# A change to a kernel

A Trainium2 kernel in Tile. Each change is traced through the code before it is run; then its result is given, and at the end why.

## The inputs

From the reference program:

~~~python
kernel_name = 'mk_prb_d1_jaxref_r8_6bbae1'
~~~

The reference program's inputs, by name, type and shape:

~~~text
L0_attn_x: float32 [32, 256, 128]
L0_attn_Wq: float32 [128, 128]
L0_attn_Wk: float32 [128, 128]
L0_attn_Wv: float32 [128, 128]
L0_attn_Wo: float32 [128, 128]
L0_ffn_ln1_w: float32 [128]
L0_ffn_ln1_b: float32 [128]
L0_ffn_in_proj_w: float32 [384, 128]
L0_ffn_in_proj_b: float32 [384]
L0_ffn_out_proj_w: float32 [128, 128]
L0_ffn_out_proj_b: float32 [128]
L0_ffn_ln2_w: float32 [128]
L0_ffn_ln2_b: float32 [128]
L0_ffn_router_w: float32 [8, 128]
L0_ffn_w1: float32 [8, 128, 256]
L0_ffn_w2: float32 [8, 256, 128]
~~~

## The kernel

This version passes the check below.

~~~python
import math
from contextlib import ExitStack
import numpy as np
import concourse.bass as bass
import concourse.tile as tile
from concourse import mybir
from concourse._compat import with_exitstack
from concourse.ap import dram_disjoint_views
F32 = mybir.dt.float32
BF16 = mybir.dt.bfloat16
I32 = mybir.dt.int32
AF = mybir.ActivationFunctionType
ALU = mybir.AluOpType
AX = mybir.AxisListType
PSUM = bass.MemoryType.PSUM
P = 128
NB = 32
SEQ = 256
NH, HD = 16, 8
NE, FF = 8, 256
NCHUNK = 16
NTILE = 64
BLK = 256
NBLK = 2 * NTILE * P // BLK + NE - 1
EPS = 1e-5
NEG = -1.0e30
C_ID = 0
C_HALF = C_ID + P
C_M4 = C_HALF + 2
C_CAUSAL = C_M4 + 4
C_IOTA = C_CAUSAL + 32
C_TRI = C_IOTA + NE
C_ONES = C_TRI + P
C_BLK = C_ONES + P
C_BEFORE = C_BLK + NBLK
C_CEN = C_BEFORE + NE * NE
C_ALL = C_CEN + P
def constants():
    c = np.zeros((P, C_ALL), np.float32)
    c[:, C_ID:C_ID + P] = np.eye(P)
    for n in range(NH):
        g, m = n // 2 % 2, n // 4 * 2 + n % 2
        for d in range(HD):
            o = C_CEN + 64 * g + 8 * m + d
            c[8 * n:8 * n + 8, o] -= 1.0 / HD
            c[8 * n + d, o] += 1.0
    p = np.arange(P)
    c[p, C_HALF + (p // 16) % 2] = 1.0
    c[p, C_M4 + (p // 8) % 4] = 1.0
    c[:, C_CAUSAL:C_CAUSAL + 32] = np.where(np.arange(32)[None, :] <= (p % 32)[:, None], 0.0, NEG)
    c[:, C_IOTA:C_IOTA + NE] = np.arange(NE) - NE
    c[:, C_TRI:C_TRI + P] = p[:, None] < p[None, :]
    c[:, C_ONES:C_ONES + P] = 1.0
    c[:, C_BLK:C_BLK + NBLK] = BLK * np.arange(NBLK)
    e = np.arange(NE)
    c[:, C_BEFORE:C_BEFORE + NE * NE] = (e[None, :] < e[:, None]).reshape(1, -1)
    return c
@with_exitstack
def block_kernel(
    ctx: ExitStack,
    tc: tile.TileContext,
    x: bass.AP,
    Wq: bass.AP,
    Wk: bass.AP,
    Wv: bass.AP,
    Wo: bass.AP,
    ln1_w: bass.AP,
    ln1_b: bass.AP,
    in_proj_w: bass.AP,
    in_proj_b: bass.AP,
    out_proj_w: bass.AP,
    out_proj_b: bass.AP,
    ln2_w: bass.AP,
    ln2_b: bass.AP,
    router_w: bass.AP,
    w1: bass.AP,
    w2: bass.AP,
    consts: bass.AP,
    out: bass.AP,
):
    nc = tc.nc
    ctx.enter_context(nc.allow_non_contiguous_dma(reason="vectors over partitions"))
    xv = x.rearrange("s (i k c) e -> i c s k e", c=4, k=4)
    cp = ctx.enter_context(tc.tile_pool(name="cp", bufs=1))
    cst = cp.tile([P, C_CEN], F32, name="cst")
    ident = cst[:, C_ID:C_ID + P]
    half = cst[:, C_HALF:C_HALF + 2]
    iota = cst[:, C_IOTA:C_IOTA + NE]
    znT = cp.tile([P, NCHUNK, 512], F32, name="znT")
    zx = cp.tile([P, NTILE, P], F32, name="zx")
    lg = cp.tile([P, NTILE, NE], F32, name="lg")
    dp = ctx.enter_context(tc.tile_pool(name="dp", bufs=1, space=bass.MemoryType.DRAM))
    resd = dp.tile([NB, SEQ, P], F32, name="resd")
    xsd = dp.tile([NBLK * BLK, P], F32, name="xsd")
    ysd = dp.tile([NBLK * BLK, P], F32, name="ysd")
    vald = dp.tile([NCHUNK, P, 4, 16 * (HD + 1)], F32, name="vald")
    posd = dp.tile([NB, SEQ, 2], I32, name="posd")
    gated = dp.tile([NB, SEQ, 2], F32, name="gated")
    xsd_views = dram_disjoint_views(xsd, 2 * NTILE)
    rnd = dp.tile([SEQ, NB], F32, name="rnd")
    rv = resd.rearrange("s (i k c) e -> i c s k e", c=4, k=4)
    vec = cp.tile([P, 7], F32, name="vec")
    bz = cp.tile([P, 3, 1], F32, name="bz")
    l1w, l1b, l2w, l2b = (vec[:, n:n + 1] for n in range(4))
    bq, bk, bv = (vec[:, n:n + 1] for n in range(4, 7))
    bout = cp.tile([P, P], F32, name="bout")
    identb = cp.tile([P, P], BF16, name="identb")
    causalb = cp.tile([P, 32], BF16, name="causalb")
    bk4 = cp.tile([P, 4], F32, name="bk4")
    mhalf = cp.tile([P, 4, 1], F32, name="mhalf")
    mvall = cp.tile([P, NTILE, 2], F32, name="mvall")
    rsall = cp.tile([P, NTILE, 1], F32, name="rsall")
    rall = cp.tile([P, NTILE], F32, name="rall")
    rpos = cp.tile([P, 2, 2, NB], F32, name="rpos")
    wqkv = cp.tile([P, 3, P], F32, name="wqkv")
    wo = cp.tile([P, P], F32, name="wo")
    inT = cp.tile([P, 2, P], F32, name="inT")
    inV = cp.tile([P, 5, 32], F32, name="inV")
    outX = cp.tile([P, P + NE], F32, name="outX")
    outT, rP = outX[:, 0:P], inV[:, 4, 0:NE]
    rT = cp.tile([P, NE], F32, name="rT")
    rows = cp.tile([P, 3, NE], F32, name="rows")
    bh = ctx.enter_context(tc.tile_pool(name="bh", bufs=2))
    axs = ExitStack()
    ax = axs.enter_context(tc.tile_pool(name="ax", bufs=7))
    def load(i):
        xt = ax.tile([P, 4, P], F32, tag="xt", name=f"xt{i}")
        for c in range(4):
            nc.sync.dma_start(xt[32 * c:32 * c + 32], xv[i, c])
        return xt
    pu = ctx.enter_context(tc.tile_pool(name="pu", bufs=4, space=PSUM))
    pw = ctx.enter_context(tc.tile_pool(name="pw", bufs=4, space=PSUM))
    def bank_u(shape, name):
        return pu.tile(shape, F32, tag="u", name=name)
    def bank_w(shape, name):
        return pw.tile(shape, F32, tag="w", name=name)
    late = znT[:, NCHUNK - 2:NCHUNK].rearrange("p i t -> p (i t)").rearrange("p (n m) -> p n m", m=P)
    ipw, opw, qkw, rw, bvs = late[:, 0:3], late[:, 3], late[:, 4:6], late[0:NE, 6], late[:, 7]
    qkT, ccen, l1bs = zx[:, NTILE - 2:NTILE], zx[:, NTILE - 3], zx[:, NTILE - 4]
    ipb, bT = zx[:, NTILE - 7:NTILE - 4], zx[:, NTILE - 8]
    def loads():
        xts[0] = load(0)
        for n, v in enumerate((ln1_w, ln1_b, ln2_w, ln2_b)):
            nc.scalar.dma_start(vec[:, n:n + 1], v.rearrange("(p o) -> p o", o=1))
        nc.scalar.dma_start(vec[:, 4:7], in_proj_b.rearrange("(t p) -> p t", p=P))
        nc.sync.dma_start(cst, consts[:, 0:C_CEN])
        nc.sync.dma_start(ipw, in_proj_w.rearrange("(t p) e -> p t e", p=P))
        nc.scalar.dma_start(opw, out_proj_w)
        nc.scalar.dma_start(l1bs, ln1_b.partition_broadcast(P))
        nc.scalar.dma_start(rw, router_w)
        nc.scalar.dma_start(bout, out_proj_b.partition_broadcast(P))
        xts[1] = load(1)
        nc.sync.dma_start(qkw[:, 0, :], Wq)
        nc.sync.dma_start(qkw[:, 1, :], Wk)
        xts[2] = load(2)
        nc.sync.dma_start(ccen, consts[:, C_CEN:C_ALL])
        nc.sync.dma_start(wqkv[:, 2, :], Wv)
        nc.sync.dma_start(wo, Wo)
    def set_in():
        pt = bank_u([P, 4, P], "pt0")
        for n in range(3):
            nc.tensor.transpose(pt[:, n, :], ipw[:, n, :], ident)
        nc.tensor.transpose(pt[:, 3, :], opw, ident)
        pr = bank_u([P, NE], "ptr")
        nc.tensor.transpose(pr, rw, ident[0:NE, 0:NE])
        nc.vector.tensor_scalar(inT, pt[:, 0:2, :], l1w, None, ALU.mult)
        nc.vector.memset(inV[:, 4, :], 0.0)
        nc.vector.tensor_scalar(
            inV[:, 0:4, :].rearrange("p j (g d) -> p j g d", g=4),
            pt[:, 2, :].rearrange("p (g j d) -> p j g d", j=4, g=4),
            l1w, None, ALU.mult,
        )
        nc.vector.tensor_copy(rT, pr)
        nc.vector.tensor_scalar(rP, rT, l2w, None, ALU.mult)
        nc.vector.tensor_tensor(ipb, ipw, l1bs.unsqueeze(1).to_broadcast([P, 3, P]), ALU.mult)
        nc.vector.tensor_reduce(bz, ipb, AX.X, ALU.add)
        nc.vector.tensor_tensor(vec[:, 4:7], vec[:, 4:7], bz.rearrange("p n o -> p (n o)"), ALU.add)
        nc.vector.tensor_scalar(bk4, cst[:, C_M4:C_M4 + 4], bk, None, ALU.mult)
        nc.vector.tensor_copy(outT, pt[:, 3, :])
        nc.vector.tensor_copy(bvs, bv.to_broadcast([P, P]))
        pbo = bank_u([P, P], "pbo")
        nc.tensor.matmul(pbo, bvs, outT, start=True, stop=True)
        nc.vector.tensor_tensor(bout, bout, pbo, ALU.add)
    def set_rest():
        pt = bank_w([P, 3, P], "pt1")
        nc.tensor.transpose(pt[:, 0, :], qkw[:, 0, :], ident)
        nc.tensor.transpose(pt[:, 1, :], qkw[:, 1, :], ident)
        nc.tensor.transpose(pt[:, 2, :], bout, ident)
        nc.vector.tensor_copy(qkT, pt[:, 0:2, :])
        nc.vector.tensor_copy(bT, pt[:, 2, :])
        nc.vector.tensor_copy(bvs, l2b.to_broadcast([P, P]))
        pb = bank_w([P, 2, P], "pqkw")
        for n in range(2):
            nc.tensor.matmul(pb[:, n, :], qkT[:, n, :], ccen, start=True, stop=True)
        nc.vector.tensor_copy(wqkv[:, 0:2, :], pb)
        pr = bank_w([P, 4, NE], "prr")
        nc.tensor.matmul(pr[:, 0, :], bT, rP, start=True, stop=True)
        nc.tensor.matmul(pr[:, 1, :], cst[:, C_ONES:C_ONES + P], rP, start=True, stop=True)
        nc.tensor.matmul(pr[:, 2, :], bvs, rT, start=True, stop=True)
        nc.tensor.matmul(pr[:, 3, :], opw, rP, start=True, stop=True)
        nc.vector.tensor_copy(rows, pr[:, 0:3, :])
        nc.vector.tensor_copy(outX[:, P:P + NE], pr[:, 3, :])
    NV, NQ = 3, 2
    vaugs = [bh.tile([P, 2, NH, 32], F32, tag=f"va{n}", name=f"va{n}", bufs=1) for n in range(NV)]
    mts = [bh.tile([P, 2, P], F32, tag=f"mt{n}", name=f"mt{n}", bufs=1) for n in range(2)]
    qkts = [bh.tile([P, 2, 2, 2, 8, 16], F32, tag=f"qk{n}", name=f"qk{n}", bufs=1) for n in range(NQ)]
    def set_second(n):
        if n < NV:
            va = vaugs[n]
            nc.gpsimd.memset(va, 0.0)
            for h in range(2):
                nc.gpsimd.memset(va.rearrange("p i (m h) d -> p (i m) h d", h=2)[:, :, h, 16 + h:17 + h], 1.0)
        if n < 2:
            nc.gpsimd.memset(mts[n], 0.0)
            nc.gpsimd.memset(qkts[n], 0.0)
            for ti in range(2):
                nc.gpsimd.memset(qkts[n][:, ti, 1].rearrange("p g m r -> p (g m) r")[:, :, 9:10], 1.0)
    apools = ExitStack()
    a1 = apools.enter_context(tc.tile_pool(name="a1", bufs=1))
    a2 = apools.enter_context(tc.tile_pool(name="a2", bufs=2))
    vs = [a1.tile([P, 4, 4, 4, HD + 1], F32, tag=f"v{n}", name=f"v{n}") for n in range(2)]
    vbs = [a1.tile([P, 4, 4, 16 * (HD + 1)], F32, tag=f"vb{n}", name=f"vb{n}") for n in range(2)]
    def set_values(n):
        nc.gpsimd.memset(vs[n].rearrange("p j k g d -> p (j k g) d")[:, :, HD:HD + 1], 1.0)
        nc.gpsimd.memset(vbs[n], 0.0)
    NZ = 32
    zero = a1.tile([P, 1, NBLK * BLK // NZ], F32, tag="zero", name="zero")
    xsz = xsd.rearrange("(p r) w -> p (r w)", p=P).rearrange("p (n w) -> p n w", n=NZ)
    def clear(n):
        nc.sync.dma_start(xsz[:, 3 * n:min(3 * n + 3, NZ)], zero.to_broadcast([P, min(3, NZ - 3 * n), NBLK * BLK // NZ]))
    xts, rss, nrm, r2s, mvs, zns, qTs, kbt, scs, prs, pTs, wps, os, oTs, x1s = ({} for _ in range(15))
    def stats(src, tag, i, bufs=2):
        st = a2.tile([P, 4, 6], F32, tag="st", name=f"st{tag}{i}")
        if tag == "c":
            mv, rs = mvall[:, 4 * i:4 * i + 4, :], rsall[:, 4 * i:4 * i + 4, :]
        else:
            mv = a2.tile([P, 4, 2], F32, tag="mv", name=f"mv{i}")
            rs = a2.tile([P, 4, 1], F32, tag="rs", name=f"rs{i}")
        for k in range(4):
            nc.vector.bn_stats(st[:, k, :], src[:, k, :])
            nc.vector.bn_aggr(mv[:, k, :], st[:, k, :])
        nc.gpsimd.tensor_scalar(rs, mv[:, :, 1:2], EPS, None, ALU.add)
        nc.gpsimd.tensor_tensor(rs, rs, mhalf, ALU.pow)
        return mv, rs
    def measure(i):
        mv, rs = stats(xts[i], "a", i)
        nb = a2.tile([P, 4, 1], F32, tag="nb", name=f"nb{i}")
        nc.gpsimd.tensor_tensor(nb, mv[:, :, 0:1], rs, ALU.mult)
        nc.gpsimd.tensor_scalar(nb, nb, -1.0, None, ALU.mult)
        r2 = a2.tile([P, 4, 1], F32, tag="r2", name=f"r2{i}")
        nc.gpsimd.tensor_tensor(r2, rs, rs, ALU.mult)
        nc.gpsimd.tensor_tensor(r2, r2, mv[:, :, 1:2], ALU.mult)
        nc.gpsimd.tensor_scalar(r2, r2, EPS, None, ALU.add)
        nc.gpsimd.tensor_tensor(r2, r2, mhalf, ALU.pow)
        r2s[i] = r2
        nrm[i] = rs, nb, r2
    def invert(i):
        nc.vector.reciprocal(rall[:, 4 * i:4 * i + 4], r2s.pop(i).rearrange("p k o -> p (k o)"))
    def tokens(i):
        return zx[:, 4 * i:4 * i + 4]
    def norms(i):
        rs, nb, r2 = nrm.pop(i)
        for k in range(4):
            nc.scalar.activation(
                tokens(i)[:, k, :], xts[i][:, k, :], AF.Identity, bias=nb[:, k, :], scale=rs[:, k, :]
            )
        zns[i] = a2.tile([P, 4, P], F32, tag="zn", name=f"zn{i}")
        nc.gpsimd.tensor_tensor(zns[i], tokens(i), r2.to_broadcast([P, 4, P]), ALU.mult)
    def transposed(src, tag, i):
        pt = bank_u([P, 4, P], f"pt{tag}{i}")
        for k in range(4):
            nc.tensor.transpose(pt[:, k, :], src[:, k, :], ident)
        return pt.rearrange("p k t -> p (k t)")
    def turn_in(i):
        nc.scalar.copy(znT[:, i, :], transposed(zns.pop(i), "b", i))
        nc.gpsimd.tensor_tensor(tokens(i), tokens(i), bout.unsqueeze(1).to_broadcast([P, 4, P]), ALU.add)
    def project_in(i):
        zT = znT[:, i, :]
        pk = bank_w([P, 512], f"pk{i}")
        nc.tensor.matmul(pk, inT[:, 1, :], zT, start=True, stop=True)
        kb = kbt[i] = a2.tile([P, 4, 512], F32, tag="kb", name=f"kb{i}")
        for j in range(4):
            m = cst[:, C_M4 + j:C_M4 + j + 1]
            nc.scalar.activation(kb[:, j, :], pk, AF.Identity, bias=bk4[:, j:j + 1], scale=m)
        pq = bank_u([P, 512], f"pq{i}")
        nc.tensor.matmul(pq, inT[:, 0, :], zT, start=True, stop=True)
        qTs[i] = a2.tile([P, 512], F32, tag="qT", name=f"qT{i}")
        nc.scalar.activation(qTs[i], pq, AF.Identity, bias=bq, scale=1.0)
        v = vs[i % 2]
        for h in range(2):
            pv = bank_u([P, 5, 2, 32], f"pv{i}_{h}")
            for k in range(2):
                o = (2 * h + k) * P
                nc.tensor.matmul(pv[:, :, k, :], zT[:, o:o + P], inV, start=True, stop=True)
            nc.scalar.copy(
                v[:, :, 2 * h:2 * h + 2].rearrange("p j k g d -> p j (k g) d")[:, :, :, 0:HD],
                pv[:, 0:4].rearrange("p j k (g d) -> p j (k g) d", d=HD),
            )
            t = slice(4 * i + 2 * h, 4 * i + 2 * h + 2)
            nc.vector.tensor_tensor(
                lg[:, t, :], pv[:, 4, :, 0:NE], rall[:, t].unsqueeze(2).to_broadcast([P, 2, NE]), ALU.mult
            )
        nc.sync.dma_start(vald[i], v.rearrange("p j k g d -> p j (k g d)"))
    def spread(i):
        for j in range(4):
            nc.sync.dma_start(
                vbs[i % 2][32 * j:32 * j + 32, j], vald[i].rearrange("(c t) j w -> j t c w", c=4)[j]
            )
    def scores(i):
        qT, kb = qTs.pop(i), kbt.pop(i)
        sc = scs[i] = [bank_w([P, 4, P], f"sc{i}_{g}") for g in range(4)]
        for g in range(4):
            nc.tensor.matmul(
                sc[g].rearrange("p k (j t) -> p (k j) t", t=32),
                identb,
                causalb.unsqueeze(1).to_broadcast([P, 16, 32]),
                start=True,
                stop=True,
            )
        for k in range(4):
            for g in range(4):
                r = 32 * g
                for c in range(4):
                    o = k * P + 32 * c
                    nc.tensor.matmul(
                        sc[g][32 * c:32 * c + 32, k, :],
                        qT[r:r + 32, o:o + 32],
                        kb[r:r + 32, :, o:o + 32],
                        start=False,
                        stop=True,
                        skip_group_check=True,
                    )
        prs[i] = [
            a2.tile([P, 2, 16, 32], F32, tag=f"pr{h}", name=f"pr{i}_{h}", bufs=1) for h in range(2)
        ]
    def lessened(i, g):
        s = scs[i][g].rearrange("p k (j t) -> p (k j) t", t=32)
        mx = a2.tile([P, 16, 1], F32, tag="mx", name=f"mx{i}_{g}")
        nc.vector.tensor_reduce(mx, s, AX.X, ALU.max)
        nc.vector.tensor_tensor(prs[i][g // 2][:, g % 2], s, mx.to_broadcast([P, 16, 32]), ALU.subtract)
    def exponents(i, h):
        nc.scalar.activation(prs[i][h], prs[i][h], AF.Exp, scale=1.0 / math.sqrt(HD))
    def turn_weights(i, g):
        pT = a2.tile([P, 512], F32, tag="pT", name=f"pT{i}_{g}", bufs=5)
        pr = prs[i][g // 2][:, g % 2].rearrange("p (k j) t -> p k (j t)", k=4)
        nc.scalar.copy(pT, transposed(pr, f"p{g}_", i))
        pTs[i, g] = pT
    def weigh(i, h):
        vb = vbs[i % 2].rearrange("p j c (k g d) -> p k c g j d", k=4, g=4)
        po = wps[i, h] = bank_u([P, 2, 4, 4, HD + 1], f"po{i}_{h}")
        for k in range(2):
            for g in range(4):
                for c in range(4):
                    o = (2 * h + k) * P + 32 * c
                    nc.tensor.matmul(
                        po[32 * c:32 * c + 32, k, g],
                        pTs[i, g][:, o:o + 32],
                        vb[:, 2 * h + k, c, g],
                        start=True,
                        stop=True,
                    )
        if h == 1:
            for g in range(4):
                del pTs[i, g]
    def divide(i, h):
        if h == 0:
            os[i] = a2.tile([P, 4, P], F32, tag="o", name=f"o{i}", bufs=1)
        ov = os[i].rearrange("p (h k) (a d) -> p h (k a) d", h=2, d=HD)
        pf = wps.pop((i, h)).rearrange("p k g j d -> p (k g j) d")
        den = a2.tile([P, 32, 1], F32, tag="den", name=f"aden{i}_{h}")
        nc.vector.reciprocal(den, pf[:, :, HD:HD + 1])
        nc.vector.tensor_tensor(ov[:, h], pf[:, :, 0:HD], den.to_broadcast([P, 32, HD]), ALU.mult)
    def turn_out(i):
        oTs[i] = a2.tile([P, 512], F32, tag="oT", name=f"oT{i}", bufs=1)
        nc.scalar.copy(oTs[i], transposed(os.pop(i), "o", i))
    def project_out(i):
        oT = oTs.pop(i)
        x1 = x1s[i] = a2.tile([P, 4, P], F32, tag="x1", name=f"x1{i}")
        for h in range(2):
            px = bank_w([P, 2, P + NE], f"px{i}_{h}")
            for k in range(2):
                o = (2 * h + k) * P
                nc.tensor.matmul(px[:, k, :], oT[:, o:o + P], outX, start=True, stop=True)
            nc.vector.tensor_tensor(
                x1[:, 2 * h:2 * h + 2, :], px[:, :, 0:P], tokens(i)[:, 2 * h:2 * h + 2, :], ALU.add
            )
            l = lg[:, 4 * i + 2 * h:4 * i + 2 * h + 2, :]
            nc.vector.tensor_tensor(l, l, px[:, :, P:P + NE], ALU.add)
        mvs[i], rss[i] = stats(x1, "c", i)
        xt = xts.pop(i)
        nc.gpsimd.tensor_tensor(xt, xt, x1, ALU.add)
        for c in range(4):
            nc.sync.dma_start(rv[i, c], xt[32 * c:32 * c + 32])
    def normalise(i, eng, ks):
        x1, mv, rs = x1s[i], mvs[i], rss[i]
        for k in ks:
            eng.tensor_scalar(
                tokens(i)[:, k, :], x1[:, k, :], mv[:, k, 0:1], rs[:, k, :], ALU.subtract, ALU.mult
            )
    def scale_back():
        pr = bank_u([NTILE, P], "pra")
        nc.tensor.transpose(pr, rall, ident)
        ra = a1.tile([NTILE, P], F32, tag="ra", name="ra")
        nc.vector.tensor_copy(ra, pr)
        nc.sync.dma_start(rnd.rearrange("(n c) s -> n (c s)", c=4), ra)
        nc.sync.dma_start(rpos[:, 0], rnd.rearrange("(i t) s -> t i s", t=P))
        nc.vector.tensor_scalar(rpos[:, 1], rpos[:, 0], 1.0 / math.sqrt(HD - 1), None, ALU.mult)
    def chunk(i):
        return 0 <= i < NCHUNK
    def first_rounds():
        loads()
        nc.vector.memset(mhalf, -0.5)
        measure(0)
        nc.gpsimd.tensor_copy(identb, ident)
        nc.gpsimd.tensor_copy(causalb, cst[:, C_CAUSAL:C_CAUSAL + 32])
        norms(0)
        set_in()
        invert(0)
        measure(1)
        set_values(0)
        for i in range(-2, NCHUNK):
            if chunk(i + 5):
                xts[i + 5] = load(i + 5)
            if 0 <= i < (NZ + 2) // 3:
                clear(i)
            if chunk(i + 2):
                turn_in(i + 2)
            if chunk(i - 1):
                weigh(i - 1, 1)
            if chunk(i):
                lessened(i, 2)
            if chunk(i - 1):
                divide(i - 1, 1)
            if chunk(i):
                lessened(i, 3)
                turn_weights(i, 0)
                turn_weights(i, 1)
                exponents(i, 1)
            if chunk(i - 1):
                turn_out(i - 1)
            if chunk(i + 1):
                spread(i + 1)
            if chunk(i + 2):
                project_in(i + 2)
            if i == NCHUNK - 1:
                gather(0)
                gather(1)
                project(0, 0)
                project_rest(0, 0)
            if chunk(i - 1):
                project_out(i - 1)
            if chunk(i):
                turn_weights(i, 2)
                turn_weights(i, 3)
            if i == -2:
                set_rest()
                set_values(1)
                nc.gpsimd.memset(zero, 0.0)
            if 3 <= i < 3 + NV:
                set_second(i - 3)
            if chunk(i + 3):
                norms(i + 3)
            if chunk(i + 3):
                invert(i + 3)
            if chunk(i + 4):
                measure(i + 4)
            if i == NCHUNK - 1:
                project(0, 1)
                project_rest(0, 1)
            if chunk(i - 1):
                normalise(i - 1, nc.gpsimd, (0, 1))
            if chunk(i + 1):
                scores(i + 1)
            if chunk(i + 1):
                lessened(i + 1, 0)
                lessened(i + 1, 1)
                exponents(i + 1, 0)
            if chunk(i):
                weigh(i, 0)
            if i == NCHUNK - 1:
                turn_qk(0)
            if chunk(i):
                divide(i, 0)
            if chunk(i - 1):
                normalise(i - 1, nc.vector, (2, 3))
            if i == NCHUNK - 3:
                scale_back()
    def last_rounds():
        n = NCHUNK - 1
        weigh(n, 1)
        divide(n, 1)
        yield turn_out(n)
        yield project_out(n)
        yield normalise(n, nc.vector, range(4))
    xs_all = znT.rearrange("p i (b s) -> p (i b) s", s=NB)
    NU = 2 * NB
    pps = {}
    xs, ot, qas, kas, exs, pos, oas, res = {}, {}, {}, {}, {}, {}, {}, {}
    def gather(s):
        xs[s] = bh.tile([P, SEQ], F32, tag="xs", name=f"xs{s}", bufs=2)
        nc.scalar.copy(xs[s], xs_all[:, :, s])
    def fetch_residual(s):
        res[s] = b2.tile([P, 2, P], F32, tag="res", name=f"res{s}", bufs=NB // 2 + 4)
        nc.sync.dma_start(res[s], resd[s].rearrange("(i t) e -> t i e", t=P))
    def project(s, ti):
        pp = bank_w([P, 3, P], f"pp{s}_{ti}")
        nc.tensor.matmul(
            pp.rearrange("p n m -> p (n m)"), xs[s][:, ti * P:(ti + 1) * P],
            wqkv.rearrange("p n m -> p (n m)"), start=True, stop=True,
        )
        sq = bh.tile([P, 32, HD], F32, tag="sq", name=f"sq{s}_{ti}", bufs=1)
        pqk = pp[:, 0:2].rearrange("p n (a d) -> p (n a) d", d=HD)
        nc.scalar.activation(sq, pqk, AF.Square, scale=rpos[:, 1, ti, s:s + 1])
        qk = qkts[s % NQ][:, ti].rearrange("p n g m r -> p (n g m) r")
        nc.scalar.activation(qk[:, :, 0:HD], pqk, AF.Identity, scale=rpos[:, 0, ti, s:s + 1])
        pps[s, ti] = pp, sq
    def project_rest(s, ti):
        pp, sq = pps.pop((s, ti))
        vo = vaugs[s % NV][:, ti].rearrange("p (m h) d -> p m h d", h=2)
        pi = pp[:, 2].rearrange("p (m h d) -> p m h d", h=2, d=HD)
        r = rpos[:, 0, ti, s:s + 1]
        nc.scalar.activation(vo[:, :, 0, 0:8], pi[:, :, 0], AF.Identity, scale=r)
        qk = qkts[s % NQ][:, ti].rearrange("p n g m r -> p (n g m) r")
        nc.vector.tensor_reduce(qk[:, :, HD:HD + 1], sq, AX.X, ALU.add)
        nc.vector.tensor_scalar(vo[:, :, 1, 8:16], pi[:, :, 1], r, None, ALU.mult)
    def turn_qk(u):
        s, g = divmod(u, 2)
        pp = bank_w([P, 2, 2, P], f"pqk{u}")
        for n in range(2):
            for ti in range(2):
                nc.tensor.transpose(
                    pp[:, n, ti, :], qkts[s % NQ][:, ti, n, g].rearrange("p m r -> p (m r)"), ident
                )
        pp = pp.rearrange("p n t m -> p n (t m)")
        qas[u] = qa = bh.tile([P, SEQ], F32, tag="qa", name=f"qa{u}", bufs=4)
        nc.scalar.copy(qa, pp[:, 0, :])
        kas[u] = ka = bh.tile([P, 2, SEQ], F32, tag="ka", name=f"ka{u}", bufs=4)
        nc.scalar.activation(ka[:, 1, :], pp[:, 1, :], AF.Identity, scale=half[:, 1:2])
        nc.vector.tensor_scalar(ka[:, 0, :], pp[:, 1, :], half[:, 0:1], None, ALU.mult)
    def scores_of(t):
        sm, sT = [], []
        for x in range(2 if t >= 0 else 4 if t % 4 == 2 and t < -2 else 2 if t == -2 else 0):
            if t + LEAD + x < 8 * NU:
                y = t + LEAD + x
                sm.append((y, (bank_w if x < 2 else bank_u)([P, 2, SEQ], f"sm{y}")))
        for x in range(2):
            if 0 <= t + x < 8 * NU:
                y = t + x
                sT.append((y, bank_u([P, 2, SEQ], f"sT{y}")))
        for i in range(2):
            for y, sc in sm:
                u, h, r = y // 8, y // 4 % 2, 32 * (y % 4)
                nc.tensor.matmul(
                    sc[:, i, :], qas[u][r:r + 32, i * P:(i + 1) * P], kas[u][r:r + 32, h, :],
                    start=True, stop=True,
                )
            for y, sc in sT:
                u, h, r = y // 8, y // 4 % 2, 32 * (y % 4)
                nc.tensor.matmul(
                    sc[:, i, :], kas[u][r:r + 32, h, i * P:(i + 1) * P], qas[u][r:r + 32, :],
                    start=True, stop=True,
                )
        for y, sc in sm:
            o = 32 * (y % 4) + 16 * (y // 4 % 2) + 9
            nc.vector.tensor_reduce(mts[y // 8 % 2][:, :, o:o + 1], sc, AX.X, ALU.max, negate=True)
        for y, sc in sT:
            exs[y] = b2.tile([P, 2, SEQ], F32, tag="ex", name=f"ex{y}", bufs=10)
            nc.scalar.activation(exs[y], sc, AF.Exp, scale=1.0 / HD)
    def weigh_head(u, h):
        s, g = divmod(u, 2)
        if h == 0:
            pos[u] = bank_u([P, SEQ], f"pav{u}")
        for ti in range(2):
            for j in range(4):
                nc.tensor.matmul(
                    pos[u][32 * j:32 * j + 32, :],
                    vaugs[s % NV][:, ti, 4 * j + 2 * g + h, :],
                    exs[8 * u + 4 * h + j][:, ti, :],
                    start=(h == 0 and ti == 0),
                    stop=(h == 1 and ti == 1),
                )
        if h == 1:
            oas[u] = b2.tile([P, SEQ], F32, tag="oa", name=f"oa{u}")
            nc.scalar.copy(oas[u], pos.pop(u))
    def divide_lessen(u):
        old, new = 0 <= u < NU, 0 <= u + 2 < NU
        pt = bank_u([P, 4, P], f"pt{u}")
        if old:
            oa = oas.pop(u)
            for si in range(2):
                nc.tensor.transpose(pt[:, si, :], oa[:, si * P:(si + 1) * P], ident)
        if new:
            for si in range(2):
                nc.tensor.transpose(pt[:, 2 + si, :], mts[u % 2][:, si, :], ident)
        if old:
            s, g = divmod(u, 2)
            ptv = pt[:, 0:2].rearrange("p i (j r) -> p (i j) r", r=32)
            den = b2.tile([P, 8, 2], F32, tag="den", name=f"den{u}")
            nc.vector.reciprocal(den, ptv[:, :, 16:18])
            if g == 0:
                ot[s] = b2.tile([P, 2, P], F32, tag="ot", name=f"ot{s}")
            nc.vector.tensor_tensor(
                ot[s].rearrange("p i (j g h d) -> p (i j) g h d", g=2, h=2, d=HD)[:, :, g],
                ptv[:, :, 0:16].rearrange("p a (h d) -> p a h d", d=HD),
                den.unsqueeze(3).to_broadcast([P, 8, 2, HD]),
                ALU.mult,
            )
        if new:
            nc.vector.tensor_tensor(
                qas[u + 2], qas[u + 2], pt[:, 2:4].rearrange("p i s -> p (i s)"), ALU.add
            )
    def turn(s):
        pt = bank_u([P, 2, P], f"po{s}")
        o = ot.pop(s)
        for si in range(2):
            nc.tensor.transpose(pt[:, si, :], o[:, si, :], ident)
        oT = b2.tile([P, SEQ], F32, tag="oT", name=f"boT{s}")
        nc.vector.tensor_copy(oT, pt.rearrange("p i s -> p (i s)"))
        return oT
    def close(s, oT):
        py = bank_u([P, 2, P], f"py{s}")
        for i in range(2):
            nc.tensor.matmul(py[:, i, :], oT[:, i * P:(i + 1) * P], wo, start=True, stop=True)
        nc.vector.tensor_tensor(res[s], res[s], py, ALU.add)
        part(s)
    gt = {}
    def r_tile(name, *shape, dt=F32):
        pool = r1 if name in ("gates", "posi", "posb", "gateb", "ebi") else rt
        gt[name] = pool.tile([P, *shape], dt, tag=name, name=name)
        return gt[name]
    all8 = [P, NTILE, NE]
    io = iota.unsqueeze(1).to_broadcast(all8)
    def over8(ap):
        return ap.to_broadcast(all8)
    def first_max(src, m, oh):
        t = gt["t"]
        yield nc.vector.tensor_reduce(m, src, AX.X, ALU.max)
        yield nc.vector.tensor_tensor(t, src, over8(m), ALU.is_equal)
        yield nc.vector.tensor_tensor(t, t, io, ALU.mult)
        yield nc.vector.tensor_reduce(gt["m"], t, AX.X, ALU.min)
        yield nc.vector.tensor_tensor(oh, io, over8(gt["m"]), ALU.is_equal)
    def route():
        m = r_tile("m", NTILE, 1)
        t = r_tile("t", NTILE, NE)
        gates = r_tile("gates", NTILE, 2)
        oh1, oh2 = r_tile("oh1", NTILE, NE), r_tile("oh2", NTILE, NE)
        yield nc.gpsimd.tensor_tensor(
            t, mvall[:, :, 0:1].to_broadcast(all8), rows[:, 1:2, :].to_broadcast(all8), ALU.mult
        )
        yield nc.gpsimd.tensor_tensor(lg, lg, t, ALU.subtract)
        yield nc.gpsimd.tensor_tensor(lg, lg, rows[:, 0:1, :].to_broadcast(all8), ALU.add)
        yield nc.gpsimd.tensor_tensor(lg, lg, rsall.to_broadcast(all8), ALU.mult)
        yield nc.gpsimd.tensor_tensor(lg, lg, rows[:, 2:3, :].to_broadcast(all8), ALU.add)
        yield nc.vector.tensor_reduce(m, lg, AX.X, ALU.max)
        yield nc.vector.tensor_tensor(lg, lg, over8(m), ALU.subtract)
        yield nc.scalar.activation(lg, lg, AF.Exp)
        yield nc.vector.tensor_reduce(m, lg, AX.X, ALU.add)
        yield nc.vector.reciprocal(m, m)
        yield nc.vector.tensor_tensor(lg, lg, over8(m), ALU.mult)
        yield from first_max(lg, gates[:, :, 0:1], oh1)
        yield nc.vector.scalar_tensor_tensor(lg, oh1, -2.0, lg, ALU.mult, ALU.add)
        yield from first_max(lg, gates[:, :, 1:2], oh2)
        a, b = r_tile("cnt0", NTILE, NE), r_tile("cnt1", NTILE, NE)
        yield nc.vector.tensor_tensor(a, oh1, oh2, ALU.add)
        d = 1
        while d < NTILE:
            yield nc.vector.tensor_tensor(b[:, d:], a[:, d:], a[:, 0:NTILE - d], ALU.add)
            yield nc.gpsimd.tensor_copy(b[:, 0:d], a[:, 0:d])
            a, b = b, a
            d *= 2
        pc = bank_w([P, 2, NE], "pc")
        nc.tensor.matmul(pc[:, 0, :], cst[:, C_TRI:C_TRI + P], a[:, NTILE - 1, :], start=True, stop=True)
        nc.tensor.matmul(pc[:, 1, :], cst[:, C_ONES:C_ONES + P], a[:, NTILE - 1, :], start=True, stop=True)
        n8 = r_tile("n8", 2, NE)
        yield nc.vector.tensor_copy(n8, pc)
        cmp1 = r_tile("cmp1", NE, NBLK)
        blks = cst[:, C_BLK:C_BLK + NBLK]
        yield nc.vector.tensor_tensor(
            cmp1,
            n8[:, 1, :].unsqueeze(2).to_broadcast([P, NE, NBLK]),
            blks.unsqueeze(1).to_broadcast([P, NE, NBLK]),
            ALU.is_gt,
        )
        nb = r_tile("nb", NE, 1)
        yield nc.vector.tensor_reduce(nb, cmp1, AX.X, ALU.add)
        yield nc.vector.tensor_scalar(nb, nb, float(BLK), None, ALU.mult)
        cmp2 = r_tile("cmp2", NE, NE)
        before = cst[:, C_BEFORE:C_BEFORE + NE * NE].rearrange("p (a b) -> p a b", b=NE)
        yield nc.vector.tensor_tensor(
            cmp2, before, nb.rearrange("p e o -> p o e").to_broadcast([P, NE, NE]), ALU.mult
        )
        base = r_tile("base", NE, 1)
        yield nc.vector.tensor_reduce(base, cmp2, AX.X, ALU.add)
        yield nc.vector.tensor_tensor(nb, base, nb, ALU.add)
        yield nc.vector.tensor_tensor(
            cmp1.rearrange("p e n -> p (e n)").rearrange("p (n e) -> p n e", e=NE),
            blks.unsqueeze(2).to_broadcast([P, NBLK, NE]),
            nb.rearrange("p e o -> p o e").to_broadcast([P, NBLK, NE]),
            ALU.is_ge,
        )
        eb = r_tile("eb", NBLK, 1)
        yield nc.vector.tensor_reduce(
            eb, cmp1.rearrange("p e n -> p (e n)").rearrange("p (n e) -> p n e", e=NE), AX.X, ALU.add
        )
        ebi = r_tile("ebi", NBLK, 1, dt=I32)
        yield nc.vector.tensor_scalar(ebi, eb, float(NE - 1), None, ALU.min)
        yield nc.vector.tensor_tensor(
            n8[:, 0, :], n8[:, 0, :], base.rearrange("p e o -> p (e o)"), ALU.add
        )
        yield nc.vector.tensor_scalar(n8[:, 0, :], n8[:, 0, :], -1.0, None, ALU.add)
        yield nc.vector.tensor_tensor(a, a, n8[:, 0:1, :].to_broadcast(all8), ALU.add)
        posi = r_tile("posi", NTILE, 2, dt=I32)
        for n, oh in enumerate((oh1, oh2)):
            yield nc.vector.tensor_tensor(oh, oh, a, ALU.mult)
            yield nc.vector.tensor_reduce(m, oh, AX.X, ALU.add)
            yield nc.vector.tensor_copy(posi[:, :, n:n + 1], m)
        fetch_weights()
        for name, dram, src, dt in (("posb", posd, posi, I32), ("gateb", gated, gates, F32)):
            dv = dram.rearrange("s (n c) u -> c s n u", c=4)
            for c in range(4):
                nc.sync.dma_start(dv[c], src[32 * c:32 * c + 32])
            dst = r_tile(name, NB, 2, 2, dt=dt)
            for ti in range(2):
                nc.sync.dma_start(dst[:, :, ti, :], dram[:, ti * P:(ti + 1) * P, :].rearrange("s t u -> t s u"))
        for n in range(2):
            for k in range(NTILE):
                yield nc.gpsimd.indirect_dma_start(
                    xsd_views[n * NTILE + k],
                    bass.IndirectOffsetOnAxis(ap=posi[:, k, n:n + 1], axis=0),
                    zx[:, k, :],
                    None,
                )
    xb, wb, hb, yb = {}, {}, {}, {}
    def fetch_weights():
        wall = r1.tile([P, NE, 2, FF], F32, tag="wall", name="wall")
        nc.sync.dma_start(wall[:, :, 0, :], w1.rearrange("e p f -> p e f"))
        for e in range(NE):
            nc.sync.dma_start(
                wall[:, e, 1, :].rearrange("p (f h) -> p f h", f=2), w2[e].rearrange("(f p) h -> p f h", p=P)
            )
        gt["wall"] = wall
    def fetch(n):
        xb[n] = c2.tile([P, 2, P], F32, tag="xb", name=f"xb{n}", bufs=AHEAD + 1)
        nc.sync.dma_start(xb[n], xsd[n * BLK:(n + 1) * BLK].rearrange("(p j) w -> p j w", j=2))
    def select(n):
        e = nc.vector.value_load(gt["ebi"][0:1, n, :], min_val=0, max_val=NE - 1)
        w = c2.tile([P, 2, FF], F32, tag="w", name=f"w{n}", bufs=4)
        nc.vector.tensor_copy(w, gt["wall"][:, bass.ds(e, 1)].rearrange("p o t f -> p (o t) f"))
        wb[n] = w[:, 0, :], w[:, 1, :].rearrange("p (f h) -> p f h", f=2)
    def enter(n):
        px = bank_u([P, 2, P], f"px{n}")
        for j in range(2):
            nc.tensor.transpose(px[:, j, :], xb[n][:, j, :], ident)
        del xb[n]
        hb[n] = c2.tile([P, BLK], F32, tag="xT", name=f"xT{n}")
        nc.scalar.activation(
            hb[n], px.rearrange("p j t -> p (j t)"), AF.Identity, bias=l2b, scale=l2w
        )
    def hidden(n):
        ph = bank_w([P, 2, BLK], f"ph{n}")
        xT = hb.pop(n)
        for f in range(2):
            nc.tensor.matmul(ph[:, f, :], wb[n][0][:, f * P:(f + 1) * P], xT, start=True, stop=True)
        yb[n] = c2.tile([P, 2, BLK], F32, tag="ge", name=f"ge{n}")
        nc.scalar.activation(yb[n], ph, AF.Gelu)
    def leave(n):
        pe = bank_u([P, 2, P], f"pe{n}")
        ge, w2b = yb.pop(n), wb.pop(n)[1]
        for j in range(2):
            for f in range(2):
                nc.tensor.matmul(
                    pe[:, j, :], ge[:, f, j * P:(j + 1) * P], w2b[:, f, :], start=(f == 0), stop=(f == 1)
                )
        ye = c2.tile([P, 2, P], F32, tag="ye", name=f"ye{n}", bufs=3)
        nc.vector.tensor_copy(ye, pe)
        nc.gpsimd.dma_start(ysd[n * BLK:(n + 1) * BLK].rearrange("(p j) h -> p j h", j=2), ye)
    AHEAD = 6
    def enter_experts():
        for n in range(AHEAD):
            fetch(n)
        for n in range(2):
            select(n)
    def experts(between):
        for n in range(-2, NBLK):
            if n >= 0 and n + AHEAD < NBLK:
                fetch(n + AHEAD)
            if n + 2 < NBLK:
                if n >= 0:
                    select(n + 2)
                enter(n + 2)
            if n == -1:
                between()
            if 0 <= n + 1 < NBLK:
                hidden(n + 1)
            if n >= 0:
                leave(n)
    yg = {}
    left = {s: 2 for s in range(NB)}
    def part(s):
        left[s] -= 1
        if left[s] == 0:
            nc.sync.dma_start(out[s].rearrange("(i t) e -> t i e", t=P), res.pop(s))
    def combine():
        order = [*range(10), *range(NB - 6, NB), *range(10, NB - 6)]
        for i in range(NB + BEHIND):
            if i < NB:
                s = order[i]
                yg[s] = b2.tile([P, 2, 2, P], F32, tag="yg", name=f"yg{s}", bufs=BEHIND + 1)
                for ti in range(2):
                    for n in range(2):
                        yield nc.gpsimd.indirect_dma_start(
                            yg[s][:, ti, n, :],
                            None,
                            ysd,
                            bass.IndirectOffsetOnAxis(ap=gt["posb"][:, s, ti, n:n + 1], axis=0),
                        )
            if i >= BEHIND:
                z = order[i - BEHIND]
                while z not in res:
                    yield True
                y = yg.pop(z)
                yf = y.rearrange("p i n e -> p (i n) e")
                gf = gt["gateb"][:, z].rearrange("p i n -> p (i n)").unsqueeze(2).to_broadcast([P, 4, P])
                nc.gpsimd.tensor_tensor(yf, yf, gf, ALU.mult)
                for n in range(2):
                    nc.gpsimd.tensor_tensor(res[z], res[z], y[:, :, n, :], ALU.add)
                part(z)
    BEHIND = 2
    RESIDUALS = {18 + i: [18 + i, NB - 6 + 2 * i, NB - 5 + 2 * i] for i in range(3)}
    LEAD = 14
    oTb = {}
    todo = []
    def some(n):
        while n > 0 and todo:
            if next(todo[0], None) is None:
                todo.pop(0)
            else:
                n -= 1
    def first_quarter(u):
        if 0 <= u - 1 < NU:
            weigh_head(u - 1, 1)
    def step(t):
        u, x = divmod(t, 8)
        scores_of(t)
        if x == 0 and u != NU // 2:
            first_quarter(u)
        if x == 2:
            if 1 <= u // 2 + 2 < NB:
                project(u // 2 + 2, u % 2)
            if u % 2 == 1 and 0 <= (u - 3) // 2 < NB:
                oTb[(u - 3) // 2] = turn((u - 3) // 2)
            if u % 2 == 0 and 0 <= (u - 4) // 2 < NB:
                close((u - 4) // 2, oTb.pop((u - 4) // 2))
            if 1 <= u // 2 + 2 < NB:
                project_rest(u // 2 + 2, u % 2)
        if x == 4:
            if 0 <= u - 1 < NU or 0 <= u + 1 < NU:
                divide_lessen(u - 1)
            if 1 <= u + 3 < NU:
                turn_qk(u + 3)
            if u % 2 == 0 and 0 <= u // 2 < NB:
                for s in RESIDUALS.get(u // 2, [u // 2] if u // 2 < NB - 6 else []):
                    fetch_residual(s)
        if x == 6:
            if 0 <= u < NU:
                weigh_head(u, 0)
            if u % 2 == 0 and 2 <= u // 2 + 3 < NB:
                gather(u // 2 + 3)
    with tc.manual_schedule():
        first_rounds()
        rest = last_rounds()
        for t in range(-LEAD, 0, 2):
            next(rest, None)
            step(t)
        assert next(rest, 0) == 0
        apools.close()
        axs.close()
        r1 = ctx.enter_context(tc.tile_pool(name="r1", bufs=1))
        b2 = ctx.enter_context(tc.tile_pool(name="b2", bufs=2))
        rts = ExitStack()
        rt = rts.enter_context(tc.tile_pool(name="rt", bufs=1))
        todo.append(route())
        for t in range(0, 8 * NU + 20, 2):
            u, x = divmod(t, 8)
            if t == 4 * NU - 4:
                some(1000)
                rts.close()
                c2 = ctx.enter_context(tc.tile_pool(name="c2", bufs=2))
                enter_experts()
            if t == 4 * NU:
                experts(lambda: first_quarter(u))
                todo.append(combine())
            if u < NU // 2:
                some((2, 1, 1, 0)[x // 2] if t < 96 else (3, 3, 2, 0)[x // 2])
            else:
                some((1, 1, 1, 2)[x // 2])
            step(t)
        some(1000)
_INS = [
    "L0_attn_x", "L0_attn_Wq", "L0_attn_Wk", "L0_attn_Wv", "L0_attn_Wo", "L0_ffn_ln1_w", "L0_ffn_ln1_b",
    "L0_ffn_in_proj_w", "L0_ffn_in_proj_b", "L0_ffn_out_proj_w", "L0_ffn_out_proj_b", "L0_ffn_ln2_w",
    "L0_ffn_ln2_b", "L0_ffn_router_w", "L0_ffn_w1", "L0_ffn_w2",
]
def kernel(**inputs):
    import concourse.bacc as _bacc
    from concourse.bass_utils import run_bass_kernel_spmd as _run
    nc = _bacc.Bacc("TRN2", target_bir_lowering=False, num_devices=1)
    arrays, args = {}, []
    for name, a in [*((n, inputs[n]) for n in _INS), ("consts", constants())]:
        a = np.ascontiguousarray(a)
        arrays[f"in_{name}_dram"] = a
        args.append(nc.dram_tensor(f"in_{name}_dram", a.shape, mybir.dt.from_np(a.dtype), kind="ExternalInput").ap())
    args.append(nc.dram_tensor("out_0_dram", (NB, SEQ, P), F32, kind="ExternalOutput").ap())
    with tile.TileContext(nc) as tc:
        block_kernel(tc, *args)
    r = _run(nc, [arrays], core_ids=[0])
    return r.results[0]["out_0_dram"]
~~~

## The check

Each version is built for the chip and then run in the instruction-level simulator with its race detector on. The run must end, and the outputs must be finite and agree with the reference within bounds. A version can fail by a data race, a semaphore race, a deadlock, NaN or inf, wrong values, a read of memory that it has not written, or a refusal by the build. The simulator fills memory that was never written with NaN and refuses most reads of bytes that still belong to an earlier tile. Tile gives a tile its slot at its first write; tiles of one tag take their slots in the order in which the code first writes them, while other ready work may be reordered; a deadlock over slots is found when the kernel is built.

## Change 1, to the kernel above

~~~diff
--- before.py
+++ after.py
@@ -164,6 +164,7 @@
         pr = bank_u([P, NE], "ptr")
         nc.tensor.transpose(pr, rw, ident[0:NE, 0:NE])
         nc.vector.tensor_scalar(inT, pt[:, 0:2, :], l1w, None, ALU.mult)
+        measure(1)
         nc.vector.memset(inV[:, 4, :], 0.0)
         nc.vector.tensor_scalar(
             inV[:, 0:4, :].rearrange("p j (g d) -> p j g d", g=4),
@@ -220,8 +221,9 @@
     a2 = apools.enter_context(tc.tile_pool(name="a2", bufs=2))
     vs = [a1.tile([P, 4, 4, 4, HD + 1], F32, tag=f"v{n}", name=f"v{n}") for n in range(2)]
     vbs = [a1.tile([P, 4, 4, 16 * (HD + 1)], F32, tag=f"vb{n}", name=f"vb{n}") for n in range(2)]
+    def set_ones(n):
+        nc.gpsimd.memset(vs[n].rearrange("p j k g d -> p (j k g) d")[:, :, HD:HD + 1], 1.0)
     def set_values(n):
-        nc.gpsimd.memset(vs[n].rearrange("p j k g d -> p (j k g) d")[:, :, HD:HD + 1], 1.0)
         nc.gpsimd.memset(vbs[n], 0.0)
     NZ = 32
     zero = a1.tile([P, 1, NBLK * BLK // NZ], F32, tag="zero", name="zero")
@@ -416,7 +418,8 @@
         norms(0)
         set_in()
         invert(0)
-        measure(1)
+        set_ones(0)
+        set_ones(1)
         set_values(0)
         for i in range(-2, NCHUNK):
             if chunk(i + 5):
@@ -454,12 +457,13 @@
                 turn_weights(i, 3)
             if i == -2:
                 set_rest()
-                set_values(1)
-                nc.gpsimd.memset(zero, 0.0)
             if 3 <= i < 3 + NV:
                 set_second(i - 3)
             if chunk(i + 3):
                 norms(i + 3)
+            if i == -1:
+                set_values(1)
+                nc.gpsimd.memset(zero, 0.0)
             if chunk(i + 3):
                 invert(i + 3)
             if chunk(i + 4):
~~~

### Trace

1. The hunks in order.
 - `set_in`: `measure(1)` now sits after the `inT` write. It touches a2 tags st, mv, rs, nb, r2 and `r2s[1]`, `nrm[1]`.
 - `set_values` is split: `set_ones(n)` writes column HD of `vs[n]`, and `set_values(n)` keeps `memset(vbs[n], 0.0)`.
 - `first_rounds`: `measure(1)` leaves the place after `invert(0)`; `set_ones(0)`, `set_ones(1)` enter before `set_values(0)`.
 - At i == -2, `set_values(1)` and the memset of `zero` leave. At i == -1 they return after `norms(2)`.

2. Names. `set_in` calls `measure`, a closure defined later in `block_kernel`. The call to `set_in()` happens inside `first_rounds()`, after all defs, so `measure`, `stats`, `a2` are bound. `set_ones` is defined before its use too.

3. Does `measure(1)` have its inputs? It reads `xts[1]`, set in `loads()` by `xts[1] = load(1)`, and `mhalf`, memset before `measure(0)`. Both precede `set_in()`.

4. Slots of a2, bufs=2. `measure(0)` takes the first slot of st, mv, rs, nb, r2; `measure(1)` the second. `r2` of chunk 0 is read by `norms(0)` (before `set_in`) and by `invert(0)` (after). With two slots, r2 of chunk 1 does not displace r2 of chunk 0. The next `measure` is `measure(2)` at i = -2, after `norms(1)`, `invert(1)`. Per-tag order remains 0, 1, 2. No slot wait is new.

5. Does the early `measure(1)` block something in order on Vector? Under `manual_schedule` the code order matters: bn_stats waits for the DMA of xt1, issued on sync after `ipw`. That load waits for nothing in `set_in`: ax has 7 buffers and load(1) is the second. On sync the later `qkw`, `ccen`, `wqkv`, `wo` loads also have fresh destinations. PSUM `pt` stays live through `outT`, read after measure(1); measure uses no PSUM and nothing from Tensor. No cycle.

6. Does `measure(1)` overlap memory with `set_in`? `ipb`, `bT`, `l1bs` alias zx tiles 56 to 63; `measure` writes only a2 tiles. `invert(0)` writes `rall[:, 0:4]` from `r2s.pop(0)`, still present. `invert(1)` comes at i = -2 (i+3 = 1), pops `r2s[1]`, which was set.

7. `vs` ones. First access to `vs[0]` is `project_in(0)` at i = -2: scalar copies columns 0:HD, then the DMA `vald[0]` reads all 9 columns. `set_ones(0)` precedes the loop. First access to `vs[1]` is `project_in(1)` at i = -1. Previously the ones came in i = -2; now before the loop. The copy `[:, :, :, 0:HD]` never overwrites column 8. So the ones are written first, for both. bufs=1 tags v0, v1 get their slots at that memset; they are distinct tags, no predecessor.

8. `vbs`. Shape [P, 4, 4, 144]; `spread(i)` writes partitions 32j..32j+31 at `[.., j]`; the rest must be zero, since `weigh` reads all partitions with K=128. `vbs[0]` is zeroed by `set_values(0)` before the loop; `spread(0)` runs at i = -1. `vbs[1]`: when does `spread(1)` run? `if chunk(i + 1): spread(i + 1)` with i+1 = 1 gives i = 0. `set_values(1)` now runs at i = -1, in the tail of that round, before round 0. So the memset precedes the spread in code, and Tile orders the WAW. First read is `weigh(1, 0)` at i = 1.

9. Does round -1 use `vbs[1]` otherwise? `spread(0)` touches `vbs[0]`; `scores(0)`, `lessened(0, ..)` come after and touch no vbs. `weigh(0, 0)` runs at i = 0 on `vbs[0]`. Closed.

10. `zero`. `clear(n)` first runs at `0 <= i`, so i = 0, near the round's top. The memset at i = -1 precedes it. Size and tag unchanged. `clear(i)` in rounds 0 to 10 reads it. Written in full: yes, memset of the whole tile.

11. Is each of the moved statements executed once? i takes -2, -1, ..., 15; `if i == -1` fires once. `norms(i+3)` at i = -1 is norms(2), needing `nrm[2]` from `measure(2)` at i = -2; unchanged.

12. Gpsimd queue neighbours. In `set_in`, measure(1)'s pool ops come after `norms(0)`'s zn multiply; they await Vector's bn_aggr, which awaits xt1. Vector's later work in `set_in` does not feed them. Memsets write disjoint tiles. At i = -1 the memsets follow the `zns[2]` multiply; that zn slot (bufs 2) needs zn0 released by `turn_in(0)` at i = -2, already ahead. No cycle. Pool ops of measure(1) use per-partition data, and Tile supplies waits.

13. Weighing. Nothing changes in arithmetic or tile count. The riskiest new access is the late zeroing of `vbs[1]` against `spread(1)`; `chunk(i + 1)` placing that spread at i = 0 closes it, as `0 <= i` does for `clear(0)`. A pass is forecast.

Verdict before the run: it passes the check (chance of passing: 96 in 100).

### Result

The version passed the check. It also gave the right result on a Trainium2 chip.

## Why change 1 passed

A near version read memory that it had not written, or went out of bounds:

~~~text
RuntimeError: Attempt to read data for sbuf tensor v1_115 (id: 36) accessed memory that's partially uninitialized
~~~

From that version to this one:

~~~diff
--- before.py
+++ after.py
@@ -165,4 +165,5 @@
         nc.tensor.transpose(pr, rw, ident[0:NE, 0:NE])
         nc.vector.tensor_scalar(inT, pt[:, 0:2, :], l1w, None, ALU.mult)
+        measure(1)
         nc.vector.memset(inV[:, 4, :], 0.0)
         nc.vector.tensor_scalar(
@@ -221,6 +222,7 @@
     vs = [a1.tile([P, 4, 4, 4, HD + 1], F32, tag=f"v{n}", name=f"v{n}") for n in range(2)]
     vbs = [a1.tile([P, 4, 4, 16 * (HD + 1)], F32, tag=f"vb{n}", name=f"vb{n}") for n in range(2)]
+    def set_ones(n):
+        nc.gpsimd.memset(vs[n].rearrange("p j k g d -> p (j k g) d")[:, :, HD:HD + 1], 1.0)
     def set_values(n):
-        nc.gpsimd.memset(vs[n].rearrange("p j k g d -> p (j k g) d")[:, :, HD:HD + 1], 1.0)
         nc.gpsimd.memset(vbs[n], 0.0)
     NZ = 32
@@ -415,7 +417,8 @@
         nc.gpsimd.tensor_copy(causalb, cst[:, C_CAUSAL:C_CAUSAL + 32])
         norms(0)
-        measure(1)
         set_in()
         invert(0)
+        set_ones(0)
+        set_ones(1)
         set_values(0)
         for i in range(-2, NCHUNK):
~~~

The place that could break is column `HD` of `vs[1]`. In round i = -1, `project_in(i + 2)` is `project_in(1)`. It copies into columns `0:HD` of each group of 9, then `nc.sync.dma_start(vald[i], ...)` reads all 9. `set_values(1)` stands later in that round, after `norms(i + 3)`.

In the near version the ones were still inside `set_values`, so that DMA read 64 of the 576 elements per partition before any write. Its message names `v1_115`, "partially uninitialized". The instruction is not named, but this DMA is the only instruction in the code that reads `vs[1]`.

Here `set_ones(1)` runs before the loop, so the ones precede both the copy and the DMA. What moved late has later users: `spread(1)` and `clear(0)` both come in round 0, and `weigh(1, 0)` in round 1.

The deciding rule comes from the message and the check: every byte that this DMA reads must have been written. The round order comes from the code. The chip gave the right result for this version. The near version's chip result is not run.

The trace in hindsight. The forecast was right, and step 7 decided it: it places `project_in(1)` at i = -1 and the ones before the loop. Step 13 ranks the zeroing of `vbs[1]` as riskiest, whereas the near version's fault was in `vs[1]`.

One step is false. Step 6 says "`ipb`, `bT`, `l1bs` alias zx tiles 56 to 63". By the slices, `bT` is 56, `ipb` 57 to 59 and `l1bs` 60; tile 61 is `ccen` and 62 to 63 are `qkT`. Its conclusion stands, since `measure(1)` writes only a2 tiles.

The result settles the slot and queue doubts of steps 4, 5 and 12: the build found no deadlock. No step rested on left-out lines.

To carry over. When a helper that initialises several buffers is moved later in a pipelined loop, find for each buffer the first round that writes or reads any of the bytes that the helper initialises, including the constant column a DMA carries along, and split the helper where those rounds differ.
